# A change to a kernel

A Trainium2 kernel in raw Bass. Each change is traced through the code before it is run; then its result is given, and at the end why.

## The inputs

From the reference program:

~~~python
kernel_name = 'mk_conv_attn_hybrid_d2_conv_nhwc256_f9d7fa'
~~~

The reference program's inputs, by name, type and shape:

~~~text
x: float32 [4, 56, 56, 256]
L0_conv_Wq: float32 [256, 32]
L0_conv_bq: float32 [32]
L0_conv_Wk: float32 [256, 32]
L0_conv_bk: float32 [32]
L0_conv_Wv: float32 [256, 256]
L0_conv_bv: float32 [256]
L0_conv_rpb: float32 [8, 13, 13]
L0_conv_Wp: float32 [256, 256]
L0_conv_bp: float32 [256]
L1_attn_w_qkv: float32 [256, 768]
L1_attn_b_qkv: float32 [768]
L1_attn_w_out: float32 [256, 256]
L1_attn_b_out: float32 [256]
L1_ffn_gate_w: float32 [256, 8]
L1_ffn_gate_b: float32 [8]
L1_ffn_w1: float32 [8, 256, 1024]
L1_ffn_b1: float32 [8, 1024]
L1_ffn_w2: float32 [8, 1024, 256]
L1_ffn_b2: float32 [8, 256]
~~~

## The kernel

This version passes the check below. Parts that the changes do not touch are left out, as marked.

~~~python
from contextlib import ExitStack
import numpy as np
import concourse.bass as bass
from concourse import mybir
F32 = mybir.dt.float32
F32R = mybir.dt.float32r
U32 = mybir.dt.uint32
U8 = mybir.dt.uint8
ALU = mybir.AluOpType
ACT = mybir.ActivationFunctionType
AX_X = mybir.AxisListType.X
B, H, W, C = 4, 56, 56, 256
N = H * W
T = B * N
TT = 112
NT = N // TT
GW = 4 * TT
NG = N // GW
CC = C // 128
NH, HD, LR = 8, 32, 4
K7 = 7
RPB = 2 * K7 - 1
SUB = W // K7
HT = N // NH
ROW_BLOCKS, COL_BLOCKS = 4, 7
KEYS, CHUNK, CHUNK_FROM = 280, 98, (0, 98, 182)
KEY_ROW = (0, 11, 25, 36)
KEY_COL = (0, 5, 13, 21, 29, 37, 42)
# ... lines 29 to 34 left out
KT = (N + 127) // 128
KTAIL = N - 128 * (KT - 1)
# ... lines 37 to 40 left out
        self.eng, self.sem, self.base, self.n = eng, sem, base, 0
# ... lines 42 to 52 left out
def layer0_project(nc, A, S):
    sems = []
    with ExitStack() as ctx:
        def sb(name, shape, dt=F32):
            return ctx.enter_context(nc.sbuf_tensor("p0_" + name, shape, dt))
        def sem(name):
            sems.append(nc.alloc_semaphore("p0_" + name))
            return sems[-1]
# ... lines 61 to 63 left out
        TURN, MEAN, QK, VAL = 0, 2, 3, 5
        idn = sb("idn", [TT, TT])
# ... lines 66 to 68 left out
        wv = sb("wv", [128, CC, C])
# ... lines 70 to 73 left out
        xT = sb("xT", [128, 2, CC, N])
# ... lines 75 to 80 left out
        qkh = sb("qkh", [64, N], F32R)
        qkl = sb("qkl", [64, N], F32R)
        vs = sb("vs", [98, 8, 4 * C])
        idle = sb("idle", [128, 2])
        far = sb("far", [128, 9 * KEYS])
        rp = sb("rp", [NH * RPB, RPB])
        rn = sb("rn", [NH * RPB, RPB])
        PS = ctx.enter_context(nc.psum_tensor("p0_ps", [128, 8, 512], F32))
        consts, prepared, turned, copied = sem("consts"), sem("prepared"), sem("turned"), sem("copied")
        loaded = [[sem("loaded%d%d" % (k, h)) for h in range(2)] for k in range(2)]
# ... lines 91 to 103 stand in the diff
            pool.wait_ge(filled, 2)
            for h in range(2):
                pool.wait_ge(loaded[0][h], 16)
            pool.dma_start(S["toeplitz"].rearrange("c s r w -> (c s) (r w)"), far[0:3 * SUB, 0:NH * RPB * 14])\
                .then_inc(tables_written, 16)
            for h in range(NH):
                pool.dma_start(S["bias"][h].rearrange("o p f -> p o f"),
                               far[0:TT, :].rearrange("p (o f) -> p o f", o=9)).then_inc(tables_written, 16)
            pool.wait_ge(tables_written, 16 * (NH + 1))
            for c in range(3):
                tc = COL_CASE.index(c)
                for s in range(SUB):
                    j = SUB * tc + s
                    w0 = window_start(j, W)
                    at = w0 - KEY_COL[tc]
                    pool.dma_start(S["toeplitz"][c, s, :, at:at + K7], rn[:, w0 - j + K7 - 1:w0 - j + 2 * K7 - 1])\
                        .then_inc(tables_written, 16)
            pool.wait_ge(tables_written, 16 * (NH + 1 + 3 * SUB))
            for rk in range(3):
                rb = ROW_CASE.index(rk)
                for i in range(14):
                    r = 14 * rb + i
                    w0 = window_start(r, H)
                    at, dr = 14 * (w0 - KEY_ROW[rb]), w0 - r + K7 - 1
                    for c in range(3):
                        src = S["toeplitz"][c].rearrange("s (h r) w -> h s (r w)", h=NH)[:, :, 14 * dr:14 * (dr + K7)]
                        pool.dma_start(S["bias"][:, 3 * rk + c, SUB * i:SUB * i + SUB, at:at + 14 * K7], src)\
                            .then_inc(tables_written, 16)
            pool.wait_ge(tables_written, 16 * (NH + 1 + 3 * SUB + 9 * 14))
        @block.sync
        def _(sp):
            def load(b):
                if b >= 2:
                    sp.wait_ge(turned, UNITS * (b - 1))
                for h, (j0, j1) in enumerate(HALVES):
                    sp.dma_start(xs[:, b % 2, j0:j1, :], A["x"][b, TT * j0:TT * j1, :].rearrange("(j p) c -> p j c", p=TT))\
                      .then_inc(loaded[b % 2][h], 16)
            def store_qk(b):
# ... lines 142 to 160 stand in the diff
            for dst, src in ((blk[:, :], A["group_mean"]),
                             (raw[:, :, 0:32], A["Wq0"].rearrange("(c p) n -> p c n", p=128)),
                             (raw[:, :, 32:64], A["Wk0"].rearrange("(c p) n -> p c n", p=128)),
                             (wv[:, :, :], A["Wv0"].rearrange("(c p) n -> p c n", p=128)),
                             (sqk[:, :], A["qk_scale"]),
                             (bvb[:, :], A["bv0"].rearrange("(a n) -> a n", a=1).to_broadcast([TT, C]))):
                sp.dma_start(dst, src).then_inc(consts, 16)
            for qk, src in enumerate((A["bq0"], A["bk0"])):
                for c in range(LR):
                    at = 32 * qk + SUB * c
                    sp.dma_start(bqk[at:at + SUB, :], src.rearrange("(s c a) -> c s a", c=LR, a=1)[c],
                                 allow_slow_non_contiguous=True).then_inc(consts, 16)
            load(1)
            for b in range(B):
                if b + 2 < B:
                    load(b + 2)
# ... lines 177 to 184 stand in the diff
                g, c = divmod(k, CC)
                if k == 0:
                    pe.wait_ge(loaded[b % 2][0], 16 * (b // 2 + 1))
                if k == CC * 4:
                    pe.wait_ge(loaded[b % 2][1], 16 * (b // 2 + 1))
                if b * UNITS + k >= 2:
                    pe.wait_ge(copied, b * UNITS + k - 1)
                for u in range(4):
                    last = pe.transpose(PS[:, TURN + k % 2, TT * u:TT * u + TT], xs[:, b % 2, 4 * g + u, 128 * c:128 * c + 128],
                                        idn[:, :])
# ... lines 195 to 199 left out
            def queries_and_keys(b, g):
# ... lines 201 to 203 left out
                for c in range(CC):
                    last = pe.matmul(PS[0:64, QK + n % 2, 0:GW], wqk[:, c, :], xT[:, b % 2, c, GW * g:GW * g + GW],
                                     start=(c == 0), stop=(c == CC - 1))
                last.then_inc(qk_made, 1)
            def value(b, j):
                n = VT * b + j
                if n >= 3:
                    pe.wait_ge(v_read, n - 2)
# ... lines 212 to 218 stand in the diff
            for k in range(UNITS):
                turn(0, k)
            group(0, 0)
            group(0, 1)
            pe.wait_ge(prepared, PREPARED)
            for b in range(B):
                pe.wait_ge(normed, CC * (b + 1))
                for n in range(ITEMS):
# ... lines 227 to 230 left out
                    if b + 1 < B:
# ... lines 232 to 238 left out
        def _(act):
            def take_turned(b, k):
                g, c = divmod(k, CC)
                act.wait_ge(turned, b * UNITS + k + 1)
                act.activation(xT[:, b % 2, c, GW * g:GW * g + GW], PS[:, TURN + k % 2, 0:GW], ACT.Copy).then_inc(copied, 1)
# ... lines 244 to 250 stand in the diff
            for k in range(UNITS):
                take_turned(0, k)
            root(act, rstd[:, :], spread, rooted, 1)
            act.wait_ge(prepared, PREPARED)
            for b in range(B):
                for n in range(ITEMS):
                    if n < NG:
                        high_of(b, n)
                    if b + 1 < B:
# ... lines 260 to 264 left out
        def _(dve):
            ch = Count(dve, chain, 0)
            def collect(b, k):
                g, c = divmod(k, CC)
                dve.wait_ge(copied, b * UNITS + k + 1)
                last = dve.bn_stats(stats[:, c, g, :], xT[:, b % 2, c, GW * g:GW * g + GW])
# ... lines 271 to 288 left out
                ch.after(dve.reciprocal(rstd[:, :], rstd[:, :]))
            def normalise(b, c):
                dve.tensor_scalar(xT[:, b % 2, c, :], xT[:, b % 2, c, :], gm[:, c:c + 1], rstd[:, c:c + 1],
                                  ALU.subtract, ALU.mult).then_inc(normed, 1)
# ... lines 293 to 306 stand in the diff
                                  bvb[0:98, :].rearrange("p (s d) -> p s d", d=HD), ALU.add).then_inc(v_read, 1)
            dve.memset(idle[:, :], 0.0)
            dve.memset(far[:, :], FAR).then_inc(filled, 1)
            dve.wait_ge(rpb_loaded, 16)
# ... lines 311 to 316 left out
            dve.wait_ge(consts, CONSTS)
            for c in range(CC):
                for qk in range(2):
                    cols = slice(32 * qk, 32 * qk + 32)
                    dve.tensor_scalar(wqk[:, c, cols].rearrange("p (c s) -> p c s", s=SUB),
                                      raw[:, c, cols].rearrange("p (s c) -> p c s", c=LR),
                                      (-HD ** -0.5, 1.0)[qk], None, ALU.mult).then_inc(prepared, 1)
# ... lines 324 to 328 left out
            for b in range(B):
                for n in range(ITEMS):
# ... lines 331 to 334 left out
                    if b + 1 < B:
# ... lines 336 to 349 left out
def layer0_attend(nc, A, S):
    sems = []
    with ExitStack() as ctx:
        def sb(name, shape, dt=F32):
            return ctx.enter_context(nc.sbuf_tensor("n0_" + name, shape, dt))
        def sem(name):
            sems.append(nc.alloc_semaphore("n0_" + name))
            return sems[-1]
# ... lines 358 to 364 stand in the diff
        idn = sb("idn", [TT, TT])
        bias = sb("bias", [TT, 4, 9, KEYS])
        qn = sb("qn", [128, SUB, HT])
        kn = sb("kn", [128, SUB, HT])
        qp = sb("qp", [128, NBLK, TT], F32R)
        kp = sb("kp", [128, H, W], F32R)
        vt = sb("vt", [CHUNK, 2, COL_BLOCKS, 3, 128])
# ... lines 372 to 374 left out
        PTs = sb("PTs", [CHUNK, 8, 3 * TT])
        mx = sb("mx", [TT, 8])
        rs = sb("rs", [TT, 8])
        rc = sb("rc", [TT, 8])
# ... lines 379 to 384 stand in the diff
        normed, turned, copied = sem("normed"), sem("turned"), sem("copied")
        mixed, out_read, stored = sem("mixed"), sem("out_read"), sem("stored")
        def since(eng, semaphore, it, each, k):
            if it * each + k > 0:
# ... lines 389 to 391 left out
        def bank_free_at(m):
            return m - 3 if m >= 3 else (U - 1, U - 3, U - 2)[m] - U
        block = ctx.enter_context(nc.Block())
        @block.sync
# ... lines 396 to 404 stand in the diff
                    at = slice(14 * KEY_ROW[rb] + CHUNK_FROM[m] + skip, 14 * KEY_ROW[rb] + CHUNK_FROM[m] + CHUNK)
                    sp.dma_start(vt[skip:CHUNK, rb % 2, :, m, :], S["vw"][b, g][:, at, :].rearrange("x p d -> p x d"))\
                      .then_inc(v_loaded[rb % 2], 16)
            def load_bias(g, rk):
                for hh in range(4):
                    sp.dma_start(bias[:, hh, 3 * rk:3 * rk + 3, :],
                                 S["bias"][4 * g + hh, 3 * rk:3 * rk + 3].rearrange("o p f -> p o f"))\
                      .then_inc(bias_loaded[rk], 16)
            def store(g, b, it, rb):
                sp.wait_ge(out_read, it * NBLK + 7 * (rb + 1))
                since(sp, stored, it, 4 * 16, 16 * rb)
                at = slice(14 * W * rb, 14 * W * (rb + 1))
                sp.dma_start(S["y0T"][b * 2 + g][:, at], yT[:, at]).then_inc(stored, 16)
            def body(it):
                g, b = divmod(it, B)
                before = divmod(it - 1, B) if it > 0 else None
                after = divmod(it + 1, B) if it < ITS - 1 else None
                for rb in range(ROW_BLOCKS):
# ... lines 423 to 431 left out
                    if rb == 0 and after is not None:
                        sp.wait_ge(placed, it * 8 + 8)
                        load_qk(*after)
                    if it == B - 1 and rb == 1:
                        load_bias(1, 0)
                    if it == B - 1 and rb == 3:
# ... lines 438 to 448 stand in the diff
                body(it)
            store(1, B - 1, ITS - 1, ROW_BLOCKS - 1)
            sp.wait_ge(stored, ITS * ROW_BLOCKS * 16)
        @block.gpsimd
        def _(pool):
            def place(it, rb):
                r0, r1 = PIECES[rb]
                pool.tensor_copy(qp[:, COL_BLOCKS * rb:COL_BLOCKS * (rb + 1), :].rearrange("p x (i s) -> p x i s", s=SUB),
                                 qn[:, :, 98 * rb:98 * (rb + 1)].rearrange("p s (i x) -> p x i s", x=COL_BLOCKS))\
                    .then_inc(placed, 1)
                pool.tensor_copy(kp[:, r0:r1, :].rearrange("p i (x s) -> p (i x) s", s=SUB),
                                 kn[:, :, 7 * r0:7 * r1].rearrange("p s y -> p y s")).then_inc(placed, 1)
            pool.memset(kn[:, :, :], 0.0).then_inc(zeroed, 1)
            pool.wait_ge(loaded, NLOAD)
            for rb in range(ROW_BLOCKS):
                place(0, rb)
            for it in range(1, ITS):
                pool.wait_ge(loaded, (it + 1) * NLOAD)
# ... lines 467 to 470 left out
        def _(pe):
            def scores(it, n):
                rb, tc = divmod(n, COL_BLOCKS)
# ... lines 474 to 476 left out
                for hh in range(4):
                    rows = slice(32 * hh, 32 * hh + 16)
                    pe.matmul(PS[0:TT, hh, 0:KEYS].rearrange("p (r c) -> p r c", c=14), qp[rows, n, :],
                              kp[rows, KEY_ROW[rb]:KEY_ROW[rb] + 20, KEY_COL[tc]:KEY_COL[tc] + 14],
                              start=True, stop=True).then_inc(scored, 1)
            def turn(it, n):
                for hh in range(4):
                    m = 4 * n + hh
                    since(pe, copied, it, U, bank_free_at(m) + 1)
                    pe.matmul(PS[0:TT, turn_bank(m), 384:384 + TT], idn[:, :], idn[:, :], start=True, stop=True)
                    pe.wait_ge(normed, it * U + m + 1)
                    for c, k0 in enumerate(CHUNK_FROM):
                        last = pe.transpose(PS[0:CHUNK, turn_bank(m), TT * c:TT * c + TT], P[:, m % RP, k0:k0 + CHUNK],
                                            idn[:, :])
                    last.then_inc(turned, 1)
            def mix(it, n):
                rb, tc = divmod(n, COL_BLOCKS)
# ... lines 494 to 497 left out
                for c in range(3):
                    for hh in range(4):
                        last = pe.matmul(PS[32 * hh:32 * hh + 32, OUT, 0:TT], vt[:, rb % 2, tc, c, 32 * hh:32 * hh + 32],
                                         PTs[:, (4 * n + hh) % 8, TT * c:TT * c + TT], start=(c == 0), stop=(c == 2))
                last.then_inc(mixed, 1)
            def body(it, first):
                for n in range(NBLK):
# ... lines 505 to 508 left out
                        turn(it - 1, NBLK - 2 + n)
                    if n >= 3:
                        mix(it, n - 3)
# ... lines 512 to 518 stand in the diff
            mix(ITS - 1, NBLK - 3)
            turn(ITS - 1, NBLK - 1)
            mix(ITS - 1, NBLK - 2)
            mix(ITS - 1, NBLK - 1)
        @block.vector
        def _(dve):
            def maxima(it, n):
                rb, tc = divmod(n, COL_BLOCKS)
# ... lines 527 to 542 left out
            def read_out(it, n):
                rb, tc = divmod(n, COL_BLOCKS)
# ... lines 545 to 547 left out
                dve.tensor_copy(yT[:, 14 * W * rb:14 * W * (rb + 1)].rearrange("p (i c) -> p i c", c=W)[:, :, 8 * tc:8 * tc + 8],
                                PS[:, OUT, 0:TT].rearrange("p (i s) -> p i s", s=SUB)).then_inc(out_read, 1)
            def body(it, first, fresh):
                for n in range(NBLK):
                    if fresh and n in (0, 7, 21):
                        dve.wait_ge(bias_loaded[(0, 7, 21).index(n)], (it // B + 1) * 64)
# ... lines 554 to 560 left out
                    elif not first:
                        normalise(it - 1, NBLK - 1, 0)
                    if n >= 1:
                        normalise(it, n - 1, 1)
# ... lines 565 to 571 stand in the diff
                normalise(ITS - 1, NBLK - 1, pair)
            for n in range(NBLK - 4, NBLK):
                read_out(ITS - 1, n)
        @block.scalar
# ... lines 576 to 600 left out
def layer0_output(nc, A, S):
    with ExitStack() as ctx:
        def sb(name, shape, dt=F32):
            return ctx.enter_context(nc.sbuf_tensor("o0_" + name, shape, dt))
        def sem(name):
            return ctx.enter_context(nc.semaphore("o0_" + name))
        QB = 4
        G = B * NG
        RL, RT, RS = 4, 4, 3
        idn = sb("idn", [TT, TT])
# ... lines 611 to 618 left out
        xT = sb("xT", [128, 2, CC, GW])
# ... lines 620 to 624 left out
        vs = sb("vs", [TT, RS, 4, C])
        idle = sb("idle", [TT, 2])
        PS = ctx.enter_context(nc.psum_tensor("o0_ps", [128, 8, 512], F32))
        PROJ, TURN, QK, VAL = 0, 2, 4, 6
        consts, scaled = sem("consts"), sem("scaled")
        loaded = [sem("loaded%d" % k) for k in range(RL)]
# ... lines 631 to 640 left out
        def _(sp):
            def load(k):
# ... lines 643 to 647 left out
                at = slice(GW * g, GW * g + GW)
                sp.dma_start(yT[:, k % RL, :, :], S["y0T"][2 * b:2 * b + 2, :, at].rearrange("c p n -> p c n"))\
                  .then_inc(loaded[k % RL], 16)
                sp.dma_start(ts[:, k % RT, :, :], A["x"][b, at, :].rearrange("(j p) c -> p j c", p=TT))\
                  .then_inc(loaded[k % RL], 16)
# ... lines 653 to 657 left out
            def store_qkv(k):
                b, g = divmod(k, NG)
                at = slice(GW * g, GW * g + GW)
                for q in range(QB):
                    sp.wait_ge(qk_split, QB * k + q + 1)
                    for part, src in ((0, high), (1, low)):
                        sp.dma_start(S["q1" if q < 2 else "k1"][part, b * 2 + q % 2, :, at],
                                     src[:, k % RS, q, :].bitcast(F32)).then_inc(qkv_stored[k % RS], 16)
                sp.wait_ge(v_read, 2 * k + 2)
                for g2 in range(2):
                    sp.dma_start(S["v1"][b * 2 + g2, at, :].rearrange("(j p) d -> p j d", p=TT),
                                 vs[:, k % RS, :, 128 * g2:128 * g2 + 128]).then_inc(qkv_stored[k % RS], 16)
            for dst, src in ((idn[:, :], A["eye"][0:TT, 0:TT]),
                             (wp[:, :, :], A["Wp0"].rearrange("(c p) n -> p c n", p=128)),
                             (bpb[:, :], A["bp0"].rearrange("(a n) -> a n", a=1).to_broadcast([TT, C]))):
                sp.dma_start(dst, src).then_inc(consts, 16)
            load(0)
            sp.dma_start(wqkv[:, :, :], A["w_qkv"].rearrange("(c p) n -> p c n", p=128)).then_inc(consts, 16)
            sp.dma_start(bqk[:, :], A["b_qkv"][0:2 * C].rearrange("(q p) -> p q", p=128),
                         allow_slow_non_contiguous=True).then_inc(consts, 16)
            sp.dma_start(bvb[:, :], A["b_qkv"][2 * C:3 * C].rearrange("(a n) -> a n", a=1).to_broadcast([TT, C]))\
              .then_inc(consts, 16)
# ... lines 680 to 693 left out
        def _(pool):
            pool.wait_ge(consts, 96)
# ... lines 696 to 698 left out
            for k in range(G):
                pool.wait_ge(loaded[k % RL], 32 * (k // RL + 1))
# ... lines 701 to 703 left out
        def _(pe):
            def project(k):
                pe.wait_ge(loaded[k % RL], 32 * (k // RL + 1))
# ... lines 707 to 716 left out
            def turn(k):
                pe.wait_ge(normed, 4 * k + 4)
                for c in range(CC):
                    if k >= 1:
                        pe.wait_ge(copied, CC * (k - 1) + c + 1)
                    for u in range(4):
                        last = pe.transpose(PS[:, TURN + c, TT * u:TT * u + TT], xn[:, k % 2, u, 128 * c:128 * c + 128],
                                            idn[:, :])
                    last.then_inc(turned, 1)
            def queries_and_keys(k):
                pe.wait_ge(copied, CC * k + CC)
                for q in range(QB):
# ... lines 729 to 731 left out
                    for c in range(CC):
                        last = pe.matmul(PS[:, QK + n % 2, 0:GW], wqkv[:, c, 128 * q:128 * q + 128],
                                         xT[:, k % 2, c, :], start=(c == 0), stop=(c == CC - 1))
                    last.then_inc(qk_made, 1)
            def values(k):
                for half in range(2):
# ... lines 738 to 740 left out
                    for u in (2 * half, 2 * half + 1):
                        for c in range(CC):
                            last = pe.matmul(PS[0:TT, VAL + half, C * (u % 2):C * (u % 2) + C],
                                             xT[:, k % 2, c, TT * u:TT * u + TT], wqkv[:, c, 2 * C:3 * C],
                                             start=(c == 0), stop=(c == CC - 1))
                    last.then_inc(v_made, 1)
            pe.wait_ge(consts, 96)
# ... lines 748 to 756 left out
        def _(act):
            def take_turned(k):
                for c in range(CC):
# ... lines 760 to 762 left out
                    act.activation(xT[:, k % 2, c, :], PS[:, TURN + c, 0:GW], ACT.Copy).then_inc(copied, 1)
# ... lines 764 to 781 left out
        def _(dve):
            ch = Count(dve, chain, 0)
            def add_up(k):
                if k == 0:
                    dve.wait_ge(consts, 96)
# ... lines 787 to 821 left out
            def value(k, half):
# ... lines 823 to 826 left out
                dve.tensor_tensor(vs[:, k % RS, 2 * half:2 * half + 2, :],
                                  PS[0:TT, VAL + half, 0:2 * C].rearrange("p (u c) -> p u c", u=2),
# ... lines 829 to 847 left out
def layer1_attend(nc, A, S):
    with ExitStack() as ctx:
        def sb(name, shape, dt=F32):
            return ctx.enter_context(nc.sbuf_tensor("a1_" + name, shape, dt))
        def sem(name):
            return ctx.enter_context(nc.semaphore("a1_" + name))
        QUADS = 2 * B
# ... lines 855 to 857 left out
        PAIRS = KT // 2
# ... lines 859 to 865 left out
        idn = sb("idn", [128, 128])
        ones = sb("ones", [128, HD])
        qp = sb("qp", [98, 4, N], F32R)
        kp = sb("kp", [98, 4, N], F32R)
        hq = sb("hq", [96, N], F32R)
        hk = sb("hk", [96, N], F32R)
        vt = sb("vt", [128, KT, 128])
# ... lines 873 to 882 left out
        PS = ctx.enter_context(nc.psum_tensor("a1_ps", [128, 8, 512], F32))
        MAX, MIX, SUM = 3, 6, 7
        consts, cleared = sem("consts"), sem("cleared")
# ... lines 886 to 908 left out
        def shells():
            out = []
            for reach in range(NG):
                for hh in range(4):
                    for t in range(KT):
                        q_reach = (128 * t + rows_of(t) - 1) // GW
                        for k in range(NG):
                            if max(q_reach, k) == reach:
                                out.append((hh, t, k, reach))
            return out
        FIRST_MAXIMA = shells()
        def bursts():
            out, mixes, sums = [], [], []
            for n in range(2 * STEPS):
                j, t = divmod(n % STEPS, KT)
                mixes.append((n // STEPS, n % STEPS))
                if t % 2 == 1:
                    sums.append((n, (n // STEPS, j, t // 2)))
                parts = []
                if True:
                    while sums and sums[0][0] <= n - SUM_LAG:
                        parts.append(("sum",) + sums.pop(0)[1])
                    while mixes and mixes[0][0] * STEPS + mixes[0][1] < n:
                        parts.append(("mix",) + mixes.pop(0))
                out.append(parts)
# ... lines 934 to 938 left out
        for parts in opening + steady:
            for part in parts:
                if part[0] == "sum":
                    order.append(part[1:])
                elif part[2] % KT == KT - 1:
                    order.append((part[1], part[2] // KT, PAIRS))
# ... lines 945 to 959 left out
        def _(sp):
            def load_q(m, j):
                for term in range(3):
                    sp.dma_start(qp[32 * term:32 * term + 32, :, GW * j:GW * j + GW].bitcast(F32),
                                 S["q1"][(0, 0, 1)[term], m].rearrange("(h d) n -> d h n", d=HD)
                                 [:, :, GW * j:GW * j + GW]).then_inc(q_loaded[Q_PART[j]], 16)
            def load_keys(m, u):
                t0, t1 = KGROUPS[u]
                c0, c1 = 128 * t0, min(128 * t1, N)
# ... lines 969 to 972 left out
            def load_values(m, u):
                t0, t1 = KGROUPS[u]
                full = min(t1, KT - 1)
                sp.dma_start(vt[:, t0:full, :], S["v1"][m, 128 * t0:128 * full, :].rearrange("(t p) d -> p t d", p=128))                  .then_inc(v_loaded[V_PART[u]], 16)
                if t1 == KT:
                    sp.dma_start(vt[0:KTAIL, KT - 1, :], S["v1"][m, 128 * (KT - 1):N, :]).then_inc(v_loaded[V_PART[u]], 16)
            def load_head(m, hh, piece):
                head, half = slice(HD * hh, HD * hh + HD), 128 * HEAD_TILES
                for term in range(3):
                    rows = slice(32 * term, 32 * term + 32)
                    queries, keys = S["q1"][(0, 0, 1)[term], m, head, :], S["k1"][(0, 1, 0)[term], m, head, :]
                    if piece == 0:
                        sp.dma_start(hk[rows, 0:GW * (NG - 1)].bitcast(F32), keys[:, 0:GW * (NG - 1)])                          .then_inc(head_keys_loaded, 16)
                    elif piece == 1:
                        sp.dma_start(hq[rows, 0:half].bitcast(F32), queries[:, 0:half]).then_inc(head_queries_loaded, 16)
                    else:
                        sp.dma_start(hq[rows, half:N].bitcast(F32), queries[:, half:N]).then_inc(head_rest_loaded, 16)
                        sp.dma_start(hk[rows, GW * (NG - 1):N].bitcast(F32), keys[:, GW * (NG - 1):N])                          .then_inc(head_rest_loaded, 16)
# ... lines 991 to 1055 left out
            sp.dma_start(idn[:, :], A["eye"]).then_inc(consts, 16)
# ... lines 1057 to 1077 left out
        def _(pe):
# ... lines 1079 to 1100 left out
            def turn_maxima(m):
                pe.wait_ge(chain, m * CHAIN + 3)
                pe.transpose(PS[0:4 * KT, MAX + 1, 0:128], top[:, :], idn[:, :]).then_inc(top_turned, 1)
            def mix(q, n):
                j, t = divmod(n, KT)
                rows = rows_of(t)
# ... lines 1107 to 1175 left out
            pe.wait_ge(consts, 16)
# ... lines 1177 to 1285 left out
        def _(pool):
            def quad(q):
                for j in range(NG):
                    for u in range(PAIRS):
                        for pair in range(2):
                            n = KT * j + 2 * u
                            a = 2 * (PAIRS * j + u) + pair
                            if pair == 0:
                                before, at = divmod(PAIRS * j + u - 3, PAIRS * NG)
# ... lines 1295 to 1302 left out
def layer1_output(nc, A, S):
    with ExitStack() as ctx:
        def sb(name, shape, dt=F32):
            return ctx.enter_context(nc.sbuf_tensor("o1_" + name, shape, dt))
        def sem(name):
            return ctx.enter_context(nc.semaphore("o1_" + name))
        G = B * NG
        RL, RT = 4, 4
        idn = sb("idn", [TT, TT])
# ... lines 1312 to 1318 left out
        xT = sb("xT", [128, 2, CC, GW])
# ... lines 1320 to 1325 left out
        PS = ctx.enter_context(nc.psum_tensor("o1_ps", [128, 8, 512], F32))
        PROJ, TURN, GATE = 0, 2, 4
        consts = sem("consts")
        loaded = [sem("loaded%d" % k) for k in range(RL)]
# ... lines 1330 to 1334 left out
        zeroed, zero_stored, logits_stored = sem("zeroed"), sem("zero_stored"), sem("logits_stored")
        block = ctx.enter_context(nc.Block())
        @block.sync
        def _(sp):
            def load(k):
# ... lines 1340 to 1344 left out
                at = slice(GW * g, GW * g + GW)
                sp.dma_start(yT[:, k % RL, :, :], S["y1T"][2 * b:2 * b + 2, :, at].rearrange("c p n -> p c n"))\
                  .then_inc(loaded[k % RL], 16)
                sp.dma_start(ts[:, k % RT, :, :], S["t0"][b, at, :].rearrange("(j p) c -> p j c", p=TT))\
                  .then_inc(loaded[k % RL], 16)
# ... lines 1350 to 1355 left out
            for dst, src in ((idn[:, :], A["eye"][0:TT, 0:TT]),
# ... lines 1357 to 1360 left out
                sp.dma_start(dst, src).then_inc(consts, 16)
            for k in range(3):
                load(k)
            sp.wait_ge(zeroed, 1)
# ... lines 1365 to 1376 left out
        def _(pool):
            pool.wait_ge(consts, 80)
            for k in range(G):
                pool.wait_ge(loaded[k % RL], 32 * (k // RL + 1))
# ... lines 1381 to 1383 left out
        def _(pe):
            def project(k):
                pe.wait_ge(loaded[k % RL], 32 * (k // RL + 1))
# ... lines 1387 to 1415 left out
            pe.wait_ge(consts, 80)
# ... lines 1417 to 1424 left out
        def _(act):
            def take_turned(k):
                if k >= 2:
                    act.wait_ge(gated, k - 1)
                for c in range(CC):
                    act.wait_ge(turned, CC * k + c + 1)
                    act.activation(xT[:, k % 2, c, :], PS[:, TURN + c, 0:GW], ACT.Copy).then_inc(copied, 1)
# ... lines 1432 to 1438 left out
        def _(dve):
# ... lines 1440 to 1465 left out
            dve.memset(zero[:, :], 0.0).then_inc(zeroed, 1)
            dve.memset(idle[:, :], 0.0)
            dve.wait_ge(consts, 80)
# ... lines 1469 to 1482 left out
def route(nc, A, S):
    with ExitStack() as ctx:
        def sb(name, shape, dt=F32):
            return ctx.enter_context(nc.sbuf_tensor("r_" + name, shape, dt))
        def sem(name):
            return ctx.enter_context(nc.semaphore("r_" + name))
        J = B * NT
# ... lines 1490 to 1494 left out
        back = sb("back", [TT, EXP])
# ... lines 1496 to 1505 left out
        before = sb("before", [TT, EXP, J])
        zeros = sb("zeros", [TT, J])
        token = sb("token", [TT, J])
        rows = sb("rows", [TT, J, 2])
        empty = sb("empty", [112, SLOTS // 112, 2])
        PS = ctx.enter_context(nc.psum_tensor("r_ps", [128, 4, 512], F32))
        loaded, chain, told, counted, shifted = sem("loaded"), sem("chain"), sem("told"), sem("counted"), sem("shifted")
# ... lines 1513 to 1520 left out
        def _(sp):
            for dst, src in ((lg[:, :, :], S["logits"]), (back[:, :], A["back"]), (first[:, :], A["first"]),
                             (upper[:, :], A["upper"]), (token[:, :], A["token"])):
                sp.dma_start(dst, src).then_inc(loaded, 16)
# ... lines 1525 to 1550 left out
        def _(dve):
# ... lines 1552 to 1554 left out
            dve.wait_ge(loaded, 80)
# ... lines 1556 to 1589 left out
            ch.after(dve.reciprocal(rows[:, :, 1], prob[:, :]))
            dve.tensor_copy(rows[:, :, 0], token[:, :]).then_inc(placed, 1)
def experts(nc, A, S):
    with ExitStack() as ctx:
        def sb(name, shape, dt=F32):
            return ctx.enter_context(nc.sbuf_tensor("e_" + name, shape, dt))
        def sem(name):
            return ctx.enter_context(nc.semaphore("e_" + name))
        FB = FF // 128
        ST = (CAP + 127) // 128
# ... lines 1600 to 1604 left out
        idn = sb("idn", [128, 128])
# ... lines 1606 to 1614 left out
        tok = sb("tok", [128, 2, ST], U32)
# ... lines 1616 to 1633 left out
        PS = ctx.enter_context(nc.psum_tensor("e_ps", [128, 8, 512], F32))
        consts, cleared, told, high_made = sem("consts"), sem("cleared"), sem("told"), sem("high_made")
        gathered = [sem("gathered%d" % g) for g in range(SG)]
        loaded = [sem("loaded0"), sem("loaded1")]
# ... lines 1638 to 1652 left out
        def first_weights(k):
            if k < CC:
                return w1[:, k, :], w1h[:, 0, k, :], w1l[:, 0, k, :]
            at = slice(FB // 2 * (k - CC), FB // 2 * (k - CC) + FB // 2)
            return w2[:, at, :], w2h[:, 0, at, :], w2l[:, 0, at, :]
# ... lines 1658 to 1664 left out
        def _(sp):
            def load(e, p):
                sp.dma_start(tab[:, p, 0:ST - 1, :],
                             S["table"][bass.ds(e * CAP, 128 * (ST - 1)), :].rearrange("(t p) b -> p t b", p=128))\
                  .then_inc(loaded[p], 16)
                sp.dma_start(tab[0:STAIL, p, ST - 1, :], S["table"][bass.ds(e * CAP + 128 * (ST - 1), STAIL), :])\
                  .then_inc(loaded[p], 16)
                sp.dma_start(b1[:, p, :], A["b1"][e].rearrange("(c p) -> p c", p=128),
                             allow_slow_non_contiguous=True).then_inc(loaded[p], 16)
                sp.dma_start(b2b[:, p, :], A["b2"][bass.ds(e, 1), :].to_broadcast([128, C])).then_inc(loaded[p], 16)
# ... lines 1675 to 1678 left out
            sp.dma_start(idn[:, :], A["eye"]).then_inc(consts, 16)
# ... lines 1680 to 1700 left out
        def _(pool):
            def gather(e, p, t):
# ... lines 1703 to 1705 left out
                pool.indirect_dma_start(out=xg[0:size(t), p, t, :], out_offset=None, in_=S["t1"],
                                        in_offset=bass.IndirectOffsetOnAxis(ap=tok[0:size(t), p, t:t + 1], axis=0))\
                    .then_inc(gathered[t // 4], 16)
            def split_weights(e, p, u):
# ... lines 1710 to 1712 left out
                if u < 8:
                    c, at = u // 4, slice(256 * (u % 4), 256 * (u % 4) + 256)
                    raw, high, low = w1[:, c, at], w1h[:, p, c, at], w1l[:, p, c, at]
# ... lines 1716 to 1720 left out
            def scatter(e, p, t):
# ... lines 1722 to 1724 left out
                pool.indirect_dma_start(out=A["out_rows"],
                                        out_offset=bass.IndirectOffsetOnAxis(ap=tok[0:s, p, t:t + 1], axis=0),
# ... lines 1727 to 1743 left out
        def _(pe):
            def turn(e, g):
                tiles = range(4 * g, min(4 * g + 4, ST))
                pe.wait_ge(normed, e * ST + tiles[-1] + 1)
                for c in range(CC):
# ... lines 1749 to 1751 left out
                    for t in tiles:
                        last = pe.transpose(PS[:, c, 128 * (t % 4):128 * (t % 4) + size(t)],
                                            xn[0:size(t), t % 4, 128 * c:128 * c + 128],
                                            idn[0:size(t), 0:size(t)])
                    last.then_inc(turned, 1)
            def expert(i, p, more):
                e = 2 * i + p
                pe.wait_ge(weights_split, (e + 1) * ST)
                for g in range(SG):
                    tiles = range(4 * g, min(4 * g + 4, ST))
                    pe.wait_ge(low_made, e * (CC * SG) + (g + 1) * CC)
                    for f in range(FB):
                        n = g * FB + f
                        pe.wait_ge(plain_made, e * (SG * FB) + n + 1)
                        at = slice(128 * f, 128 * f + 128)
                        terms = [(a[:, p, c, at], b[:, g % 2, c, 0:width(g)])
# ... lines 1768 to 1775 left out
                    for t in tiles:
                        pe.wait_ge(scaled, e * ST + t + 1)
                        at = slice(128 * (t % 4), 128 * (t % 4) + size(t))
                        for f in range(FB):
                            if t == tiles[0]:
                                pe.wait_ge(split_made, e * (SG * FB) + g * FB + f + 1 + RH)
                            for k, (a, b) in enumerate(((hTh, w2h), (hTh, w2l), (hTl, w2h))):
                                last = pe.matmul(PS[0:size(t), 5 + t % 2, 0:C], a[:, f, at], b[:, p, f, :],
# ... lines 1784 to 1786 left out
            pe.wait_ge(consts, 16)
# ... lines 1788 to 1790 left out
        def _(act):
# ... lines 1792 to 1797 left out
            def expert(i, p, more):
                e = 2 * i + p
                act.wait_ge(loaded[p], (i + 1) * 64)
# ... lines 1801 to 1829 left out
        def _(dve):
# ... lines 1831 to 1836 left out
            def tell(i, p):
                dve.wait_ge(loaded[p], (i + 1) * 64)
                dve.tensor_copy(tok[:, p, :], tab[:, p, :, 0]).then_inc(told, 1)
# ... lines 1840 to 1923 left out
            low_of_turned(0, 0)
            normalise(first, 0, 0, 1)
            for_experts(dve, expert)
STAGES = (layer0_project, layer0_attend, layer0_output, layer1_attend, layer1_output, route, experts)
# ... lines 1928 to 1935 stand in the diff
    "q1": [2, 2 * B, 128, N],
    "k1": [2, 2 * B, 128, N],
    "v1": [2 * B, N, 128],
    "neg": [2, 4 * KT, 128],
    "y1T": [2 * B, 128, N],
    "t1": [T + 1, C],
    "logits": [TT, B * NT, EXP],
# ... lines 1943 to 1951 left out
def shape_constants():
    one = np.ones((128, 1), np.float32)
    group = C // 32
    return {
        "eye": np.eye(128, dtype=np.float32),
        "group_mean": np.kron(np.eye(128 // group, dtype=np.float32), np.full((group, group), 1.0 / group, np.float32)),
        "qk_scale": np.concatenate([one[:32] * np.float32(-HD ** -0.5), one[:32]]),
        "upper": np.triu(np.ones((TT, TT), np.float32)),
        "back": np.tile(np.arange(EXP, 0, -1, dtype=np.float32), (TT, 1)),
        "first": np.tile(np.arange(EXP, dtype=np.float32) * CAP, (TT, 1)),
        "token": np.arange(T, dtype=np.float32).reshape(B * NT, TT).T.copy(),
    }
def build(nc, A, S):
    A = dict(A)
# ... lines 1966 to 1970 left out
def kernel(**inputs):
# ... lines 1972 to 1974 left out
    arrays, A = {}, {}
# ... lines 1976 to 1978 left out
        A[short] = nc.dram_tensor("in_" + short, a.shape, mybir.dt.from_np(a.dtype), kind="ExternalInput").ap()
    A["out"] = nc.dram_tensor("result", (B, H, W, C), F32, kind="ExternalOutput").ap()
    S = {n: nc.dram_tensor("scratch_" + n, s, F32, kind="Internal").ap() for n, s in SCRATCH.items()}
# ... lines 1982 to 1984 left out
~~~

## The check

Each version is built for the chip and then run in the instruction-level simulator with its race detector on. The run must end, and the outputs must be finite and agree with the reference within bounds. A version can fail by a data race, a semaphore race, a deadlock, NaN or inf, wrong values, a read of memory that it has not written, or a refusal by the build. The simulator fills memory that was never written with NaN and refuses most reads of bytes that still belong to an earlier tile. The race detector takes semaphore waits and drains, with what follows from them, as order. Queue order serves between TensorE's matmuls and transposes, except in the row-tile case below; on another engine it does not order a compute instruction's write after an earlier compute instruction's read, whatever the distance. It also counts as data races, when nothing orders them, two engines on one PSUM bank and 32-partition quadrant, reads included; two matmuls from different row tiles of one tiling mode into one bank and quadrant; and two Pool instructions in which different Q7 cores both read or both write the same 16 partitions, the cores being counted from each operand's start partition. A wait on an engine's compute instruction covers its earlier compute instructions. Most reads of SBUF or PSUM bytes last written under another tensor's name are refused, padding included.

## Change 1, to the kernel above

~~~diff
--- before.py
+++ after.py
@@ -91,13 +91,20 @@
         stat, grouped, normed, chain = sem("stat"), sem("grouped"), sem("normed"), sem("chain")
         qk_made, qk_high, qk_split = sem("qk_made"), sem("qk_high"), sem("qk_split")
         v_made, v_read = sem("v_made"), sem("v_read")
-        qk_stored, v_stored, relaid = sem("qk_stored"), sem("v_stored"), sem("relaid")
+        qk_stored, v_stored = sem("qk_stored"), sem("v_stored")
         spread, rooted = sem("spread"), sem("rooted")
         rpb_loaded, filled, tables_written = sem("rpb_loaded"), sem("filled"), sem("tables_written")
         CONSTS = 16 * 15
         PREPARED = 2 * CC + 1
         CHAIN = 7
         HALVES = ((0, 16), (16, NT))
+        STRIP_PARTS = []
+        for tc in range(COL_BLOCKS):
+            for xb in range(COL_BLOCKS):
+                c0, c1 = max(KEY_COL[tc], SUB * xb), min(KEY_COL[tc] + 14, SUB * xb + SUB)
+                if c0 < c1:
+                    STRIP_PARTS.append((tc, xb, c0 - SUB * xb, c1 - SUB * xb, c0 - KEY_COL[tc]))
+        V_STORES = 16 * len(STRIP_PARTS)
         block = ctx.enter_context(nc.Block())
         @block.gpsimd
         def _(pool):
@@ -142,19 +149,16 @@
                 sp.wait_ge(qk_split, NG * (b + 1))
                 for qk in range(2):
                     rows = slice(32 * qk, 32 * qk + 32)
-                    for term in range(4):
-                        src = (qkh, qkl)[(term // 2, (0, 1, 1, 0)[term])[qk]]
+                    for term in range(2 + qk):
+                        src = (qkh, qkl)[term % 2]
                         sp.dma_start(S["qk0"][b, qk, :, term].rearrange("h c s t -> (c s) h t"),
                                      src[rows, :].rearrange("p (h t) -> p h t", h=NH).bitcast(F32)).then_inc(qk_stored, 16)
             def store_values(b, g):
                 sp.wait_ge(v_read, b * VT + 16 * (g + 1))
-                sp.dma_start(S["v0"][b, g].rearrange("(m t s) d -> t m (s d)", m=4, s=SUB), vs[:, 4 * g:4 * g + 4, :])\
-                  .then_inc(v_stored, 16)
-                sp.wait_ge(v_stored, 16 * (2 * b + g + 1))
-                for tc in range(COL_BLOCKS):
-                    sp.dma_start(S["vw"][b, g, tc].rearrange("(r c) d -> r c d", c=14),
-                                 S["v0"][b, g].rearrange("(r c) d -> r c d", c=W)[:, KEY_COL[tc]:KEY_COL[tc] + 14, :])\
-                      .then_inc(relaid, 16)
+                for tc, xb, s0, s1, at in STRIP_PARTS:
+                    sp.dma_start(S["vw"][b, g, tc].rearrange("(m r c) d -> r m (c d)", m=4, c=14)
+                                 [:, :, 128 * at:128 * (at + s1 - s0)],
+                                 vs[14 * xb:14 * xb + 14, 4 * g:4 * g + 4, 128 * s0:128 * s1]).then_inc(v_stored, 16)
             sp.dma_start(rp[:, :], A["rpb"].rearrange("h a b -> (h a) b")).then_inc(rpb_loaded, 16)
             sp.dma_start(idn[:, :], A["eye"][0:TT, 0:TT]).then_inc(consts, 16)
             load(0)
@@ -177,8 +181,8 @@
                 store_qk(b)
                 for g in range(2):
                     store_values(b, g)
-            sp.wait_ge(relaid, 16 * (B * 2 * COL_BLOCKS))
-            sp.wait_ge(qk_stored, 16 * (B * 8))
+            sp.wait_ge(v_stored, V_STORES * (B * 2))
+            sp.wait_ge(qk_stored, 16 * (B * 5))
         @block.tensor
         def _(pe):
             def turn(b, k):
@@ -212,7 +216,7 @@
                 g, m, hh = j // 16, j // 4 % 4, j % 4
                 tok = HT * (4 * g + hh) + 98 * m
                 for c in range(CC):
-                    last = pe.matmul(PS[0:98, VAL + n % 3, 0:C], xT[:, b % 2, c, tok:tok + 98], wv[:, c, :],
+                    last = pe.matmul(PS[0:98, VAL + n % 3, 0:C], xT[:, b % 2, c, tok:tok + 98].rearrange("p (r x) -> p x r", x=COL_BLOCKS), wv[:, c, :],
                                      start=(c == 0), stop=(c == CC - 1))
                 last.then_inc(v_made, 1)
             pe.wait_ge(consts, CONSTS)
@@ -244,7 +248,7 @@
             def high_of(b, g):
                 n = NG * b + g
                 if g == 0 and b > 0:
-                    act.wait_ge(qk_stored, 16 * 8 * b)
+                    act.wait_ge(qk_stored, 16 * 5 * b)
                 act.wait_ge(qk_made, n + 1)
                 act.activation(qkh[:, GW * g:GW * g + GW], PS[0:64, QK + n % 2, 0:GW], ACT.Identity, bias=bqk[:, 0:1])\
                    .then_inc(qk_high, 1)
@@ -293,14 +297,14 @@
             def low_of(b, g):
                 n = NG * b + g
                 if g == 0 and b > 0:
-                    dve.wait_ge(qk_stored, 16 * 8 * b)
+                    dve.wait_ge(qk_stored, 16 * 5 * b)
                 dve.wait_ge(qk_high, n + 1)
                 dve.scalar_tensor_tensor(qkl[:, GW * g:GW * g + GW], PS[0:64, QK + n % 2, 0:GW], bqk[:, 0:1],
                                          qkh[:, GW * g:GW * g + GW].bitcast(F32), ALU.add, ALU.subtract).then_inc(qk_split, 1)
             def value(b, j):
                 n = VT * b + j
                 if j % 16 == 0 and b > 0:
-                    dve.wait_ge(v_stored, 16 * (2 * (b - 1) + j // 16 + 1))
+                    dve.wait_ge(v_stored, V_STORES * (2 * (b - 1) + j // 16 + 1))
                 dve.wait_ge(v_made, n + 1)
                 dve.tensor_tensor(vs[:, j // 4, :].rearrange("p (s h d) -> p s h d", s=SUB, h=4)[:, :, j % 4, :],
                                   PS[0:98, VAL + n % 3, 0:C].rearrange("p (s d) -> p s d", d=HD),
@@ -358,7 +362,7 @@
         NBLK = ROW_BLOCKS * COL_BLOCKS
         U = 4 * NBLK
         ITS = 2 * B
-        NLOAD = 16 * 8
+        NLOAD = 16 * 16
         NV = 16 * 3
         PIECES = ((0, 11), (11, 25), (25, 36), (36, 56))
         PT, OUT = 4, 7
@@ -379,6 +383,7 @@
         yT = sb("yT", [128, N])
         PS = ctx.enter_context(nc.psum_tensor("n0_ps", [128, 8, 512], F32))
         consts, zeroed, loaded, placed = sem("consts"), sem("zeroed"), sem("loaded"), sem("placed")
+        padded = sem("padded")
         bias_loaded = [sem("bias_loaded%d" % k) for k in range(3)]
         v_loaded = [sem("v_loaded0"), sem("v_loaded1")]
         scored, maxed, exped, inverted = sem("scored"), sem("maxed"), sem("exped"), sem("inverted")
@@ -396,9 +401,12 @@
         def _(sp):
             def load_qk(g, b):
                 for hh in range(4):
-                    rows = slice(32 * hh, 32 * hh + 16)
-                    sp.dma_start(qn[rows, :, :], S["qk0"][b, 0, 4 * g + hh].rearrange("e c s t -> (e c) s t")).then_inc(loaded, 16)
-                    sp.dma_start(kn[rows, :, :], S["qk0"][b, 1, 4 * g + hh].rearrange("e c s t -> (e c) s t")).then_inc(loaded, 16)
+                    for half in range(2):
+                        rows = slice(32 * hh + 8 * half, 32 * hh + 8 * half + 8)
+                        sp.dma_start(qn[rows, :, :], S["qk0"][b, 0, 4 * g + hh, 0:2].rearrange("e c s t -> (e c) s t"))\
+                          .then_inc(loaded, 16)
+                        sp.dma_start(kn[rows, :, :], S["qk0"][b, 1, 4 * g + hh, half:half + 2].rearrange("e c s t -> (e c) s t"))\
+                          .then_inc(loaded, 16)
             def load_values(g, b, rb):
                 for m in range(3):
                     skip = 14 if m == 2 else 0
@@ -438,11 +446,12 @@
                         load_bias(1, 1)
                     if it == B and rb == 0:
                         load_bias(1, 2)
+            sp.dma_start(idn[:, :], A["eye"][0:TT, 0:TT]).then_inc(consts, 16)
+            sp.wait_ge(zeroed, 2)
+            load_qk(0, 0)
+            load_bias(0, 0)
+            sp.wait_ge(padded, 1)
             load_values(0, 0, 0)
-            load_bias(0, 0)
-            sp.dma_start(idn[:, :], A["eye"][0:TT, 0:TT]).then_inc(consts, 16)
-            sp.wait_ge(zeroed, 3)
-            load_qk(0, 0)
             load_bias(0, 1)
             load_bias(0, 2)
             for it in range(ITS):
@@ -512,7 +521,7 @@
                     elif not first:
                         mix(it - 1, NBLK - 3 + n)
             pe.wait_ge(consts, 16)
-            pe.wait_ge(zeroed, 3)
+            pe.wait_ge(zeroed, 2)
             for it in range(ITS):
                 body(it, it == 0)
             turn(ITS - 1, NBLK - 2)
@@ -565,7 +574,7 @@
                     elif not first:
                         normalise(it - 1, NBLK - 1, 1)
             dve.memset(qn[:, :, :], 0.0).then_inc(zeroed, 1)
-            dve.memset(vt[0:14, :, :, 2, :], 0.0).then_inc(zeroed, 1)
+            dve.memset(vt[0:14, :, :, 2, :], 0.0).then_inc(padded, 1)
             for it in range(ITS):
                 body(it, it == 0, it % B == 0)
             for pair in range(2):
@@ -1928,8 +1937,7 @@
 SCRATCH = {
     "toeplitz": [3, SUB, NH * RPB, 14],
     "bias": [NH, 9, TT, KEYS],
-    "qk0": [B, 2, NH, 4, LR, SUB, HT],
-    "v0": [B, 2, N, 128],
+    "qk0": [B, 2, NH, 3, LR, SUB, HT],
     "vw": [B, 2, COL_BLOCKS, H * 14, 128],
     "y0T": [2 * B, 128, N],
     "t0": [B, N, C],
~~~

### Trace

**Step 1. Inventory, in diff order.**
- Semaphores of `layer0_project`: `relaid` goes. `STRIP_PARTS` and `V_STORES` come.
- `store_qk`: `term in range(2 + qk)`, source `(qkh, qkl)[term % 2]`, scratch `qk0`.
- `store_values`: the stop through `v0`, the wait on `v_stored` and the seven relay DMAs go. Strips are stored directly from `vs` into `vw`.
- End of sync: waits on `v_stored` at `V_STORES * 8` and `qk_stored` at `16 * 20`.
- `value` on PE: the stationary operand is read in order (x r).
- `high_of`, `low_of`: threshold `16 * 5 * b`.
- `value` on DVE: threshold in units of `V_STORES`.
- `layer0_attend`: `NLOAD` is 256, `padded` is new, `load_qk` goes in halves, startup is reordered, `zeroed` is awaited at 2.
- Scratch: `qk0` has 3 terms, `v0` is gone.

**Step 2. Strip count.** KEY_COL is 0, 5, 13, 21, 29, 37, 42, each strip 14 columns wide. tc=0 covers 0..13, so xb 0 and 1, 2 parts. tc=1 covers 5..18, so xb 0, 1, 2, 3 parts. tc=3 covers 21..34, so xb 2, 3, 4, 3 parts. tc=6 covers 42..55, so xb 5 and 6, 2 parts. The sum is 2+3+3+3+3+3+2 = 19, and `V_STORES` is 304. The final wait is 304*8 = 2432, which matches 8 calls of `store_values`.

**Step 3. Do the strips carry the right values?** Formerly row t of `vs` held token 98m+t, and position (98m+t)*8+s equals 56*row+col with t = 7r+xb and col = 8xb+s. The new stationary order puts token 7r+xb on partition 14xb+r. The DMA takes `vs[14 * xb:14 * xb + 14, 4 * g:4 * g + 4, 128 * s0:128 * s1]`, with s outermost in the free layout and 128 values per s. The destination `"(m r c) d -> r m (c d)"` has 4*14*14 = 784 rows, and columns `at` onward. For tc=1, xb=1: c0=8, c1=16, s0=0, s1=8, at=3, which is column 8 minus 5. Both sides are [14, 4, 1024]. Values agree. For each tc the parts tile all 14 columns, so `vw` is fully written.

**Step 4. Is the rearranged stationary operand legal?** It is [128, 7, 14], with x step 1 and r step 7, inside one partition row. Partitions come from dim 0 alone. The product has 98 columns for `PS[0:98, ...]`. Whether the builder accepts a multi-dim stationary operand is not printed; the moving `kp` operand is already multi-dim. Nothing shown refuses it.

**Step 5. The qk terms.** q stores high, low; k stores high, low, high. Half 0 pairs q(high, low) with k terms 0:2 (high, low), giving hh and ll. Half 1 pairs q(high, low) with k terms 1:3 (low, high), giving hl and lh. The former list (h,h,l,l) against (h,l,l,h) has the same four products. q term 2 is never written, and `S["qk0"][b, 0, ..., 0:2]` never reads it. Each half fills 8 rows, so rows 0..15 of each 32 are filled as before.

**Step 6. qk_stored.** Each b issues 2+3 = 5 stores, 80 counts. For b=1 both `high_of` and `low_of` wait for 80. Can stores of b=1 contribute? `store_qk(1)` first waits `qk_split` at `NG * 2`, and those splits follow the wait for 80. Only the five stores of b=0 can meet it. The end count is 320 = 16*20.

**Step 7. v_stored, first trip.** The DVE wait at b=1, j=0 is for 304*(2*0+0+1) = 304, meant as "the 19 stores of b=0, g=0 have read `vs[:, 0:4]`". Which increments can be pending then? `store_values(0, 0)` issues 19 DMAs after `v_read` 16. `store_values(0, 1)` waits only `sp.wait_ge(v_read, b * VT + 16 * (g + 1))`, that is 32, and then issues 19 more on the same semaphore. Formerly `sp.wait_ge(v_stored, 16 * (2 * b + g + 1))` stood between the groups, so group 1 could not add before group 0 was whole. That wait has been removed and no line replaces it.

**Step 8. Does anything else order them?** `v_read` reaches 32 at `value(0, 31)`, ahead of `value(1, 0)` on DVE. So group 1's stores can be in flight before the DVE wait is satisfied. Between the two calls on sync the printed loop `for g in range(2): store_values(b, g)` has nothing more. Does the common queue help? The Trainium skill's DMA page states that completion is not FIFO per issuing engine, and that two DMAs in flight sharing one semaphore can fill each other's count. A mix such as 300 counts from group 0 and 4 from group 1 gives 304 while one group 0 store is unfinished. Then `value(1, 0)` may overwrite `vs[:, 0, :]` under a store still reading it.

**Step 9. Middle and last trips.** b=1, j=16 waits for 608, the sum of both groups of b=0. `store_values(1, 0)` needs `v_read` 48, which comes at j=15 of b=1, before that wait on DVE, so its increments are also free to contribute. The same holds at b=2, j=0 (912) and b=3, j=0 (1520), and b=3, j=16 (1824). The fault is structural, not one edge case.

**Step 10. NLOAD and attend startup.** `load_qk` issues 4*2*2 = 16 DMAs, 256 counts, equal to `NLOAD`. Later loads follow `placed`, so that wait stays unambiguous.

**Step 11. zeroed and padded.** `zeroed` gets one from Pool (`kn`) and one from DVE (`qn`), so 2. `padded` gets one from the `vt` memset. Could PE read the pad of `vt` unordered? Sync waits `padded` before `load_values(0, 0, 0)` and before every later value load, and the loads start at partition 14 for m=2. The printed `mix` has its waits left out. With a `v_loaded` wait there, the pad is covered through sync. `sp.wait_ge(zeroed, 2)` precedes `load_qk`, which closes the writes on `qn` and `kn`.

**Step 12. Ranking.** The values and shapes work out. The `v_stored` wait at b=1, j=0 is the first one met, and it is ambiguous by program order, whatever the timing. A data race on `vs` is its consequence, but the wait itself can be met by increments of either group, so a semaphore race is the forecast report. The later stages are not expected to be reached.

Verdict before the run: it fails with a semaphore race (chance of passing: 6 in 100).

### Result

The version was refused by the build.

~~~text
AssertionError: matmul: the stationary operand (lhsT) lowers to [[12544, 128], [1, 7], [7, 14]], which must be a [K, M] pattern with exactly one free dimension (got 3 dims including the partition dim); slice or rearrange lhsT so its free dims merge (the compiler back end: "RHS AP can only have one free dimension")
  line 1978, in build: stage(nc, A, S)
  line 186, in layer0_project: @block.tensor
  line 234, in _: value(b, n - NG)
  line 219, in value: last = pe.matmul(PS[0:98, VAL + n % 3, 0:C], xT[:, b % 2, c, tok:tok + 98].rearrange("p (r x) -> p x r", x=COL_BLOCKS), wv[:, c, :],
~~~

## Trying a fix

The build names the stationary operand of `value`: `[[12544, 128], [1, 7], [7, 14]]`. The row of `xT` is 2 * 2 * 3136 = 12544 elements; the changed matmul asks for `"p (r x) -> p x r"`, so x steps by 1 and r by 7. These free dims cannot merge, and this lhsT may have only one. The line set this off so that token 7r + xb would sit on partition 14xb + r. A repair can take a plain 98-token slice and still send each xb's 14 rows straight to `vw`. With the plain slice, token 7r + xb is on partition 7r + xb, so the store can step dim 0 by seven partitions. Seven small matmuls would need output starts such as 14, off the 32-partition tiles. Steps 7 to 9 found a second fault: both groups' 19 stores share `v_stored` without order between them.

~~~diff
--- before.py
+++ after.py
@@ -156,8 +156,11 @@
             def store_values(b, g):
                 sp.wait_ge(v_read, b * VT + 16 * (g + 1))
+                if 2 * b + g > 0:
+                    sp.wait_ge(v_stored, V_STORES * (2 * b + g))
                 for tc, xb, s0, s1, at in STRIP_PARTS:
                     sp.dma_start(S["vw"][b, g, tc].rearrange("(m r c) d -> r m (c d)", m=4, c=14)
                                  [:, :, 128 * at:128 * (at + s1 - s0)],
-                                 vs[14 * xb:14 * xb + 14, 4 * g:4 * g + 4, 128 * s0:128 * s1]).then_inc(v_stored, 16)
+                                 vs[:, 4 * g:4 * g + 4, :].rearrange("(r x) m f -> r x m f", x=COL_BLOCKS)
+                                 [:, xb, :, 128 * s0:128 * s1]).then_inc(v_stored, 16)
             sp.dma_start(rp[:, :], A["rpb"].rearrange("h a b -> (h a) b")).then_inc(rpb_loaded, 16)
             sp.dma_start(idn[:, :], A["eye"][0:TT, 0:TT]).then_inc(consts, 16)
@@ -217,5 +220,5 @@
                 tok = HT * (4 * g + hh) + 98 * m
                 for c in range(CC):
-                    last = pe.matmul(PS[0:98, VAL + n % 3, 0:C], xT[:, b % 2, c, tok:tok + 98].rearrange("p (r x) -> p x r", x=COL_BLOCKS), wv[:, c, :],
+                    last = pe.matmul(PS[0:98, VAL + n % 3, 0:C], xT[:, b % 2, c, tok:tok + 98], wv[:, c, :],
                                      start=(c == 0), stop=(c == CC - 1))
                 last.then_inc(v_made, 1)
~~~

The stationary operand has one free dim again. Each store keeps shape [14, 4, columns], with partitions 7r + xb taken through dim 0 alone, so `vw` gets the same values. The new wait puts every group's increments after the earlier groups' full counts, which makes the DVE thresholds unambiguous and adds no circular wait. The main risk is whether the build or simulator accepts a partition step of seven in a DMA; a hidden fault in the new attend startup is a smaller one. Chance of passing: 77 in 100.

The patched version was refused by the build.

~~~text
AssertionError: Cannot rearrange SBTensorHandle or PSumTensorHandle across different partitions
  line 1981, in build: stage(nc, A, S)
  line 140, in layer0_project: @block.sync
  line 186, in _: store_values(b, g)
  line 163, in store_values: vs[:, 4 * g:4 * g + 4, :].rearrange("(r x) m f -> r x m f", x=COL_BLOCKS)
~~~

### A second try, on top of the first

The lhsT refusal is gone, but the first patch fell short. The build stops at its own new line in `store_values`: `vs[:, 4 * g:4 * g + 4, :].rearrange("(r x) m f -> r x m f", x=COL_BLOCKS)` splits the partition dim, and the message says that an SBUF tensor cannot be rearranged across partitions. The reading of the first fault stands. With the slice `vs[14 * xb:14 * xb + 14, ...]` the store needs xb's 14 tokens on 14 adjacent partitions, so for that slice the reordering likely has to come before the matmul, while the tokens still lie along the free dim of `xT`. A repair can supply a buffer in (x r) order with one free dim. Pool can fill a ring of four such blocks once `normed` allows; the PE waits for each block, and Pool waits for `v_made` before it reuses a slot.

~~~diff
--- before.py
+++ after.py
@@ -82,4 +82,5 @@
         qkl = sb("qkl", [64, N], F32R)
         vs = sb("vs", [98, 8, 4 * C])
+        xv = sb("xv", [128, 4, CC, 98])
         idle = sb("idle", [128, 2])
         far = sb("far", [128, 9 * KEYS])
@@ -92,5 +93,5 @@
         qk_made, qk_high, qk_split = sem("qk_made"), sem("qk_high"), sem("qk_split")
         v_made, v_read = sem("v_made"), sem("v_read")
-        qk_stored, v_stored = sem("qk_stored"), sem("v_stored")
+        qk_stored, v_stored, relaid = sem("qk_stored"), sem("v_stored"), sem("relaid")
         spread, rooted = sem("spread"), sem("rooted")
         rpb_loaded, filled, tables_written = sem("rpb_loaded"), sem("filled"), sem("tables_written")
@@ -138,4 +139,14 @@
                             .then_inc(tables_written, 16)
             pool.wait_ge(tables_written, 16 * (NH + 1 + 3 * SUB + 9 * 14))
+            for b in range(B):
+                pool.wait_ge(normed, CC * (b + 1))
+                for j in range(VT):
+                    n = VT * b + j
+                    if n >= 4:
+                        pool.wait_ge(v_made, n - 3)
+                    tok = HT * (4 * (j // 16) + j % 4) + 98 * (j // 4 % 4)
+                    pool.tensor_copy(xv[:, n % 4, :, :].rearrange("p c (x r) -> p c x r", x=COL_BLOCKS),
+                                     xT[:, b % 2, :, tok:tok + 98].rearrange("p c (r x) -> p c x r", x=COL_BLOCKS))\
+                        .then_inc(relaid, 1)
         @block.sync
         def _(sp):
@@ -161,6 +172,5 @@
                     sp.dma_start(S["vw"][b, g, tc].rearrange("(m r c) d -> r m (c d)", m=4, c=14)
                                  [:, :, 128 * at:128 * (at + s1 - s0)],
-                                 vs[:, 4 * g:4 * g + 4, :].rearrange("(r x) m f -> r x m f", x=COL_BLOCKS)
-                                 [:, xb, :, 128 * s0:128 * s1]).then_inc(v_stored, 16)
+                                 vs[14 * xb:14 * xb + 14, 4 * g:4 * g + 4, 128 * s0:128 * s1]).then_inc(v_stored, 16)
             sp.dma_start(rp[:, :], A["rpb"].rearrange("h a b -> (h a) b")).then_inc(rpb_loaded, 16)
             sp.dma_start(idn[:, :], A["eye"][0:TT, 0:TT]).then_inc(consts, 16)
@@ -217,8 +227,7 @@
                 if n >= 3:
                     pe.wait_ge(v_read, n - 2)
-                g, m, hh = j // 16, j // 4 % 4, j % 4
-                tok = HT * (4 * g + hh) + 98 * m
+                pe.wait_ge(relaid, n + 1)
                 for c in range(CC):
-                    last = pe.matmul(PS[0:98, VAL + n % 3, 0:C], xT[:, b % 2, c, tok:tok + 98], wv[:, c, :],
+                    last = pe.matmul(PS[0:98, VAL + n % 3, 0:C], xv[:, n % 4, c, :], wv[:, c, :],
                                      start=(c == 0), stop=(c == CC - 1))
                 last.then_inc(v_made, 1)
~~~

The stationary operand is now 98 adjacent elements, and every rearrangement stays inside a partition. Block n waits for `v_made` n - 3, which covers the matmuls of block n - 4, so the ring is ordered and cannot deadlock. The PE's wait also orders Pool's read of `xT` before later transposes are announced. The ring takes 3136 bytes per partition, which likely fits. Pool's table work comes first and needs nothing from the values. Left-out lines and the attend startup remain the risk. Chance of passing: 80 in 100.

The patched version passed the check.

The pass confirms the whole patch: Pool's reordered `xv` gives PE one free dimension. It cures the fault for the check and was not run on a chip. The wait on `v_stored`, not tested alone, gives up overlap between groups' stores. That Pool's reads of `xT` come before its reuse rests partly on lines of the PE loop that are left out. It was not shown that reordering "has to come before the matmul".

## Why change 1 failed

The rule is the builder's: outside `perf_mode=DoubleRow`, a stationary operand's free dimensions must merge into one. For one run, the outer step would have to equal the inner extent, 7*14 = 98, but it is 1. Before the change, `value` took 98 adjacent tokens, and the `v0` relay needed no other partition order. The assertion fires at the first traced `value`, before any instruction is simulated.

On a chip. The build refuses this version, so no program exists and nothing reaches a chip.

The trace in hindsight. Step 4 went wrong. It formed the pattern correctly, "[128, 7, 14], with x step 1 and r step 7", then closed with "the moving `kp` operand is already multi-dim. Nothing shown refuses it." It assumed that the stationary operand may have as many free dimensions as the moving one. In the printed `scores`, `kp[rows, ...]` is the moving operand, while the stationary `qp[rows, n, :]` has one free dimension. The printed code shows the steps 1 and 7; the one-dimension limit itself is a rule of the builder.

Step 12 repeats the error in "The values and shapes work out": the shape of the stationary operand does not. It therefore ranked a simulator finding first, though the build comes before it. The counts 19, 304 and 2432 hold.

Steps 7 to 9 name a second weakness, which no run tested alone: both groups' stores increment one `v_stored`, with nothing to order the next group's increments after the counts that the DVE wait needs, or after that wait. In the patched version `store_values` waits for `V_STORES * (2 * b + g)` before it issues its stores, so each later increment is ordered after those that the DVE wait counts.

To carry over. When a change rearranges a matmul's stationary operand (outside `perf_mode=DoubleRow`), write out its [step, count] pairs and check that the free dimensions merge into one. A multi-dimensional moving operand elsewhere is no evidence for it.
